# A change to a kernel

A Trainium2 kernel in raw Bass. Each change is traced through the code before it is run; then its result is given, and at the end why.

## The inputs

The reference program's inputs, by name, type and shape:

~~~text
x: float32 [4, 512, 128]
ctx_1024: float32 [4, 32, 128]
mask_Bx1xSxS2_ik1: int32 [4, 1, 512, 32]
g_xattn: float32 [4]
g_ffn: float32 [4]
L0_xattn_Wq: float32 [128, 128]
L0_xattn_bq: float32 [128]
L0_xattn_Wk: float32 [128, 128]
L0_xattn_bk: float32 [128]
L0_xattn_Wv: float32 [128, 128]
L0_xattn_bv: float32 [128]
L0_xattn_Wo: float32 [128, 128]
L0_xattn_bo: float32 [128]
L0_ffn_ln_scale: float32 [128]
L0_ffn_ln_bias: float32 [128]
L0_ffn_gate_w: float32 [8, 128]
L0_ffn_Wg: float32 [8, 128, 256]
L0_ffn_Wu: float32 [8, 128, 256]
L0_ffn_Wd: float32 [8, 256, 128]
L0_ffn_sWg: float32 [128, 256]
L0_ffn_sWu: float32 [128, 256]
L0_ffn_sWd: float32 [256, 128]
L1_xattn_ln1_g: float32 [128]
L1_xattn_ln1_b: float32 [128]
L1_xattn_ln2_g: float32 [128]
L1_xattn_ln2_b: float32 [128]
L1_xattn_Wq: float32 [128, 128]
L1_xattn_Wk: float32 [128, 128]
L1_xattn_Wv: float32 [128, 128]
L1_xattn_Wfc: float32 [128, 128]
L1_ffn_router_w: float32 [128, 8]
L1_ffn_w1: float32 [8, 128, 512]
L1_ffn_w2: float32 [8, 512, 128]
L1_ffn_bias: float32 [1, 1, 128]
L2_xattn_Wv: float32 [8, 8]
L2_xattn_Wk: float32 [8, 8]
L2_xattn_Wq: float32 [8, 8]
L2_xattn_Wout: float32 [128, 128]
L2_xattn_bout: float32 [128]
L2_ffn_router_w: float32 [8, 128]
L2_ffn_expert_bias: float32 [8]
L2_ffn_w1: float32 [8, 256, 128]
L2_ffn_w3: float32 [8, 256, 128]
L2_ffn_w2: float32 [8, 128, 256]
L2_ffn_sw1: float32 [2, 256, 128]
L2_ffn_sw3: float32 [2, 256, 128]
L2_ffn_sw2: float32 [2, 128, 256]
L3_xattn_Wq: float32 [128, 128]
L3_xattn_bq: float32 [128]
L3_xattn_Wv: float32 [128, 128]
L3_xattn_bv: float32 [128]
L3_ffn_Wr: float32 [128, 8]
L3_ffn_W1: float32 [8, 128, 512]
L3_ffn_b1: float32 [8, 512]
L3_ffn_W2: float32 [8, 512, 128]
L3_ffn_b2: float32 [8, 128]
~~~

## The kernel

This version passes the check below. Parts that the changes do not touch are left out, as marked.

~~~python
import concourse.bass as bass
from concourse import mybir
from contextlib import ExitStack
F32 = mybir.dt.float32
BF16 = mybir.dt.bfloat16
I32 = mybir.dt.int32
U32 = mybir.dt.uint32
ALU = mybir.AluOpType
ACT = mybir.ActivationFunctionType
AX = mybir.AxisListType
P = 128
B, S, D, KEYS = 4, 512, 128, 32
TOK = B * S
NTILE = TOK // P
NG = B
GT = S // P
# ... lines 17 to 23 left out
TOPK = [2, 2, 2, 1]
# ... lines 25 to 29 left out
ROW = P + 1
NOWHERE = 2 * TOK
TILES = [(k * TOK + E * (P - 1)) // P for k in TOPK]
# ... lines 33 to 38 left out
def flamingo(nc, x_d, ctx_d, mask_d, cols_d, rows_d, attnw_d, small_d, w1_d, w2_d, b1_d, b2_d, out_d):
    ctx = ExitStack()
    with ctx:
# ... lines 42 to 45 left out
        x = sb("x", [P, NTILE, D])
        ctx_sb = sb("ctx_sb", [P, D])
        ctxn = sb("ctxn", [P, D])
# ... lines 49 to 56 left out
        tg = sb("tg", [P, 8])
        brow = sb("brow", [P, P])
        bo_rows = sb("bo_rows", [P, 2, P], BF16)
        w1 = [sb("w1_0", [P, E + 1, WIDE]), sb("w1_1", [P, E, WIDE]), sb("w1_2", [P, E + 2, WIDE])]
        w2 = [sb("w2_0", [P, E * 4, D]), sb("w2_1", [P, E * 4, D]), sb("w2_2", [P, (E + 2) * 2, D])]
# ... lines 62 to 68 left out
        v3 = sb("v3", [KEYS, B, D])
        xn = sb("xn", [P, GT, D])
# ... lines 71 to 76 left out
        xn2 = sb("xn2", [P, GT, D])
# ... lines 78 to 95 left out
        pay = sb("pay", [P, 2, NTILE, ROW])
# ... lines 97 to 101 left out
        wts = sb("wts", [P, NTILE, 2])
        picks = sb("picks", [P, NG, GT, 2, E], BF16)
# ... lines 104 to 106 left out
        gsum = sb("gsum", [P, NG, 2, E], BF16)
# ... lines 108 to 137 left out
        before = sb("before", [P, P], BF16)
# ... lines 139 to 150 left out
        unused = sb("unused", [P, 1])
        bank = [ctx.enter_context(nc.psum_tensor(f"bank{i}", [P, 512], F32)) for i in range(8)]
        slots = nc.dram_tensor("slots", [E * REGION, ROW], F32, kind="Internal").ap()
        slots1 = nc.dram_tensor("slots1", [SEG * CAP, ROW], F32, kind="Internal").ap()
        result = nc.dram_tensor("result", [2 * TOK, D], F32, kind="Internal").ap()
        C = {n: cols[:, i:i + 1] for i, n in enumerate(
            ["bq0", "bk0", "ln1_g", "ln1_b", "ln2_g", "ln2_b", "ffn_g", "ffn_b", "bq3", "bv3"])}
        router = [cols[:, 10 + E * l:10 + E * (l + 1)] for l in range(LAYERS)]
        R = {n: i * P for i, n in enumerate(["bv0", "bo0", "bo2", "bv3", "ffn1"])}
        ebias = rows[:, 5 * P:5 * P + E]
        gates = rows[:, 5 * P + E:5 * P + E + 8]
        WQ = [attnw[:, 0, :], attnw[:, 4, :], blockw[:, 0, :], attnw[:, 9, :]]
        WK = [attnw[:, 1, :], attnw[:, 5, :], blockw[:, 1, :], attnw[:, 10, :]]
        WV = [attnw[:, 2, :], attnw[:, 6, :], blockw[:, 2, :], attnw[:, 10, :]]
        WO = [attnw[:, 3, :], attnw[:, 7, :], attnw[:, 8, :], None]
        SCALE = [HD ** -0.5, HD ** -0.5, D ** -0.5, 1.0]
        ld_ctx = sem("ld_ctx")
        ld_x = sem("ld_x")
        ld_more_x = sem("ld_more_x")
        ld_small = sem("ld_small")
        ld_attn = sem("ld_attn")
        ld_mask = sem("ld_mask")
        ld_heads = sem("ld_heads")
        ld_w = [sem(f"ld_w{l}") for l in range(LAYERS)]
        zero_done = sem("zero_done")
        const = sem("const")
        blk_done = sem("blk_done")
# ... lines 178 to 191 stand in the diff
        padded = sem("padded")
        filled = [sem(f"filled{q}") for q in range(RING)]
        put = [sem(f"put{q}") for q in range(RING)]
        back = [sem(f"back{g}") for g in range(NG)]
        back_half = sem("back_half")
        out_done = sem("out_done")
        def grown(per_layer, l):
            return sum(per_layer[:l])
        PRE = [TILES[0], 0, TILES[2], 0]
        STAGED = [TILES[0], 0, TILES[2], TILES[3]]
        def tile_base(l, counts=TILES):
            return grown(counts, l)
        def ring_base(l, q, n=RING):
            return 16 * sum(len(range(q, TILES[i], n)) for i in range(l))
        def g_at(l, g):
            return l * NG + g
        def n_at(l, n):
            return l * NTILE + n
        PERIOD = [4, 4, 4, 3]
        AT = [dict(combine=-8, stats=-8, scale=-5, tokens=-3, context_T=-8, context=-7, queries=-2,
                   context_stat=1, context_root=2, context_norm=3, context_nT=5, stats_r=7, scale_r=7,
                   tokens_r=10, logits=10, pick=11, ranks=12, scatter=12,
                   place=13, next_context=18),
              dict(combine=-9, stats=-7.5, scale=-7, tokens=-4, queries=-3, stats_r=7,
                   scale_r=8, tokens_r=10, logits=10, pick=11, ranks=11, scatter=11, place=12, next_context=18),
              dict(combine=-9, stats=-7, scale=-6, tokens=-5, queries=-4, stats_r=7, scale_r=8, tokens_r=9,
# ... lines 218 to 223 stand in the diff
        FIRST_PART = [20, 0, 24, 0]
        AHEAD = [4, 0, 2, 0]
        LATE_AT = [[], [], [-12] * 4 + [-11] * 3 + [-6] * 2 + [-5], []]
        def parts_of(l, groups):
            parts = []
            for g in groups:
                parts += [(g, i) for i in range(2 * NSH[l])]
                if g > groups[0]:
                    parts.insert(len(parts) - 2 * NSH[l] + 1, (g - 1, 2 * NSH[l]))
            return parts + [(groups[-1], 2 * NSH[l])] if len(groups) else parts
        def shared_parts(l):
            return parts_of(l, range(AHEAD[l])) if NSH[l] else []
        def late_parts(l):
            return parts_of(l, range(AHEAD[l], NG)) if NSH[l] and AHEAD[l] < NG else []
        def shared_slot(l, g):
            return 2 * (g % 2) if NSH[l] == 1 else 0
        def last_step(l):
            return int(max(AT[l]["place"], AT[l]["scatter"] + 3) + 0.5) + PERIOD[l] * (NG - 1)
        def walk(l, tile, pieces, part=None):
            for s in range(int(min(AT[l].values())) - 1, last_step(l) + 1):
                for now in (s - 0.5, s):
                    if now == s:
                        tile(l, s)
                    for distance, groups, piece in pieces:
                        g, rest = divmod(now - distance, PERIOD[l])
                        if rest == 0 and g in groups:
                            piece(l, int(g))
                if part is not None and l and NSH[l - 1]:
                    for at, (g, i) in zip(LATE_AT[l - 1], late_parts(l - 1)):
                        if at == s:
# ... lines 254 to 264 left out
        def numbers(engine, table, start, n, top):
            return nc.values_load_multi_w_load_instructions(
                table[0:1, bass.ds(start, n) if not isinstance(start, int) else slice(start, start + n)],
# ... lines 268 to 278 left out
        def _(sp):
# ... lines 280 to 284 left out
            sp.dma_start(rows[:], rows_d.to_broadcast([P, 5 * P + 16])).then_inc(ld_small, 16)
# ... lines 286 to 291 left out
            sp.dma_start(slots1.rearrange("(t p) d -> p t d", p=P),
                         zeros[:].unsqueeze(1).to_broadcast([P, SEG * CAP // P, ROW])).then_inc(zero_done, 16)
# ... lines 294 to 298 left out
            for l in range(LAYERS):
                src = slots1 if l == 1 else slots
                if l != 1:
                    npad = sum(1 for i in range(l + 1) if i != 1)
# ... lines 303 to 308 left out
                sp.wait_ge(scat[l], 16 * TOPK[l] * NTILE)
# ... lines 310 to 327 left out
                for k in range(TOPK[l]):
                    sp.dma_start(pay[:, k, 0:GT // 2, 0:D],
                                 result[k * TOK:k * TOK + S // 2, :].rearrange("(t p) d -> p t d", p=P)).then_inc(back_half, 16)
                for k in range(TOPK[l]):
                    sp.dma_start(pay[:, k, GT // 2:GT, 0:D],
                                 result[k * TOK + S // 2:k * TOK + S, :].rearrange("(t p) d -> p t d", p=P)).then_inc(back[0], 16)
                for g in range(1, NG):
                    for k in range(TOPK[l]):
                        r0 = k * TOK + g * S
                        sp.dma_start(pay[:, k, g * GT:(g + 1) * GT, 0:D],
                                     result[r0:r0 + S, :].rearrange("(t p) d -> p t d", p=P)).then_inc(back[g], 16)
                if l == 0:
                    sp.dma_start(w1[3][:, 0:E], w1_d[3]).then_inc(ld_w[3], 16)
                    sp.wait_ge(Z["s_y"], NG)
                    sp.dma_start(w2[3][:, 0:4 * E], w2_d[3]).then_inc(ld_w[3], 16)
                if l == 1:
                    sp.dma_start(b1[:], b1_d).then_inc(ld_w[3], 16)
                    sp.dma_start(b2, b2_d.to_broadcast([P, E * D])).then_inc(ld_w[3], 16)
            for g in range(NG):
# ... lines 347 to 349 left out
            sp.wait_ge(out_done, 16 * NG)
        @block.gpsimd
        def _(pool):
# ... lines 353 to 372 left out
            pool.iota(pay[:, :, :, D], [[TOK, 2], [P, NTILE]], base=0, channel_multiplier=1, allow_small_or_imprecise_dtypes=True)
# ... lines 374 to 394 left out
            def own(instruction):
                selfs[0] += 1
                instruction.then_inc(Z["p_self"], 1)
                pool.wait_ge(Z["p_self"], selfs[0])
            def roots(lo, hi, done):
                own(pool.tensor_tensor(rstd[:, lo:hi], spread[:, lo:hi], minus_half[:, lo:hi], ALU.pow))
                pool.tensor_tensor(shift[:, lo:hi], away_from[:, lo:hi], rstd[:, lo:hi],
                                   ALU.mult).then_inc(done, 1)
            def root(l, g):
                pool.wait_ge(Z["a_stat"], g_at(l, g) + 1)
                if g_at(l, g):
                    pool.wait_ge(Z["a_sc"], g_at(l, g))
                roots(0, GT, Z["a_root"])
            def root_routed(l, g):
                pool.wait_ge(Z["r_stat"], g_at(l, g) + 1)
                if g_at(l, g):
                    pool.wait_ge(Z["r_sc"], g_at(l, g))
                roots(GT, 2 * GT, Z["r_root"])
                if l == 0:
                    pool.wait_ge(Z["r_spread"], g + 1)
                    if g:
                        pool.wait_ge(Z["r_pick"], g)
                    own(pool.tensor_tensor(rstd_twice[:], spread_twice[:], minus_half[:, 0:GT], ALU.pow))
                    own(pool.tensor_tensor(again[:], spread[:, GT:], rstd[:, GT:], ALU.mult))
                    pool.tensor_tensor(again[:], again[:], rstd_twice[:], ALU.mult).then_inc(Z["r_again"], 1)
            def scatter_rows(k, half):
                def scatter(l, g):
                    if k >= TOPK[l]:
                        return
                    pool.wait_ge(Z["r_pos"], g_at(l, g) + 1)
                    if k == 1:
                        pool.wait_ge(Z["r_rows"], g_at(l, g) + 1)
                    if l == 1 and g == 0 and k == half == 0:
                        pool.wait_ge(zero_done, 16)
                    for t in range(g * GT + half * GT // 2, g * GT + (half + 1) * GT // 2):
                        pool.indirect_dma_start(
                            out=(slots1 if l == 1 else slots)[:, :],
                            out_offset=bass.IndirectOffsetOnAxis(ap=pos[:, t, k:k + 1], axis=0),
# ... lines 433 to 445 stand in the diff
                      for k in range(TOPK[l]) for half in range(2)]])
                base = tile_base(l)
                for s in range(TILES[l]):
                    pool.wait_ge(Z["t_ysb"], s + (base + 1))
                    pool.wait_ge(Z["t_id"], s + (base + 1))
                    pool.sem_inc(Z["t_go"], 1)
                    pool.indirect_dma_start(
                        out=result[:, :], out_offset=bass.IndirectOffsetOnAxis(ap=row[:, s % TURN:s % TURN + 1], axis=0),
                        in_=ysb[:, s % RING, :], in_offset=None,
                        bounds_check=2 * TOK - 1, oob_is_err=False).then_inc(put[s % RING], 16)
        @block.tensor
        def _(pe):
            pe.wait_ge(const, 2)
            def context(l, g=0):
                src = ctxTn if l == 1 else ctxT
                out = bank[5]
                if l == 0:
                    pe.wait_ge(Z["c_T"], 1)
                    pe.wait_ge(ld_small, 16 * 3)
                    pe.matmul(out[:, 3 * P:3 * P + E], C["ffn_b"].to_broadcast([P, P]), router[0], start=True, stop=True)
                if l == 1:
                    pe.wait_ge(ld_attn, 16)
                if l == 2:
                    pe.wait_ge(blk_done, 1)
                pe.matmul(out[:, 0:P], WK[l], src[:], start=True, stop=True).then_inc(Z["c_k"], 1)
                if l < 3:
                    for b in range(B):
# ... lines 473 to 493 left out
            def transpose_tokens(l, g):
                if l in (1, 2) and g == 0:
                    pe.wait_ge(back[0], 16 * sum(TOPK[:l]))
                    for i in range(WARM_UP):
                        pe.matmul(bank[0][:].rearrange("p (t n) -> p t n", t=GT), onesb[:],
                                  onesb[:].unsqueeze(1).to_broadcast([P, GT, P]), start=True, stop=True)
# ... lines 500 to 503 left out
            def queries(l, g):
# ... lines 505 to 508 left out
            def tile(l, s):
# ... lines 510 to 530 left out
                if 0 <= s + 1 < NTILE:
# ... lines 532 to 537 left out
                    if n == 0 and l == 1:
                        pe.wait_ge(Z["s_x"], NG)
# ... lines 540 to 561 left out
            def scores3(l, g):
                pe.wait_ge(Z["a_qT"], g_at(l, g) + 1)
                pe.wait_ge(Z["a_sub"], n_at(3, g))
                if g == 0:
                    pe.wait_ge(Z["s_x"], 2 * NG)
# ... lines 567 to 583 left out
            def transpose_routed(l, g):
# ... lines 585 to 591 left out
                for t in range(GT):
                    last = pe.transpose(bank[1][:, t * P:(t + 1) * P], pay[:, 0, g * GT + t, 0:D], ident[:])
# ... lines 594 to 604 left out
            def ranks(l, g):
# ... lines 606 to 609 left out
                def add(out, w, counts, n, start=False, stop=False):
                    if l == 1:
                        return pe.matmul(out, w[:], counts.to_broadcast([P, n, 2, E]), start=start, stop=stop)
                    for k in range(TOPK[l]):
                        last = pe.matmul(out, w[:], counts[:, :, k:k + 1, :].to_broadcast([P, n, 2, E]),
                                         start=start and k == 0, stop=stop and k == TOPK[l] - 1)
                    return last
                pe.matmul(out, onesb[:], row_base[l == 1][:].unsqueeze(1).to_broadcast([P, GT, 2, E]), start=True, stop=False)
                for u in range(g):
                    add(out, onesb, gsum[:, u:u + 1], GT)
                for t in range(GT - 1):
                    add(out[:, t + 1:], onesb, picks[:, g, t:t + 1], GT - 1 - t)
                last = add(out, before, picks[:, g], GT, stop=True)
                if g == NG - 1:
                    total = bank[BANK_R[l][2]][:, GT * SEG:(GT + 1) * SEG].rearrange("p (t k e) -> p t k e", t=1, k=2)
                    for u in range(g):
                        add(total, onesb, gsum[:, u:u + 1], 1, start=u == 0)
                    for t in range(GT):
                        last = add(total, onesb, picks[:, g, t:t + 1], 1, stop=t == GT - 1)
# ... lines 629 to 636 left out
            def shared(l, g, i):
                n = 2 * (NG * grown(NSH, l) + NSH[l] * g) + i
                if i < 2 * NSH[l]:
# ... lines 640 to 643 left out
                    if n >= 2:
                        pe.wait_ge(Z["s_act"], n - 1)
                    pe.matmul(bank[2 + c][:], w1[l][:, E + j, c * P:(c + 1) * P], xfT[:, g * S:(g + 1) * S],
                              start=True, stop=True)
                    pe.matmul(bank[4 + c][:], w1[l][:, E + j, (2 + c) * P:(3 + c) * P], xfT[:, g * S:(g + 1) * S],
                              start=True, stop=True).then_inc(Z["s_h"], 1)
                    return
                pe.wait_ge(Z["s_act"], n)
                pe.wait_ge(Z["a_x"], n_at(l, NTILE))
                m = (0 if l == 0 else NG) + g
                if m >= 2:
                    pe.wait_ge(Z["s_x"], m - 1)
# ... lines 656 to 662 left out
                last.then_inc(Z["s_y"], 1)
            def experts(l):
# ... lines 665 to 669 left out
                def transpose_x(k):
                    q = k % RING
                    pe.wait_ge(filled[q], 16 * (k // RING + 1) + ring_base(l, q))
                    pe.transpose(bank[k % 2][:, 0:P], xg[:, q, 0:D], ident[:]).then_inc(Z["t_x"], 1)
# ... lines 674 to 679 left out
                    for c in range(WIDE // P):
                        last = pe.matmul(bank[2 + p][:, c * P:(c + 1) * P], weights[:, c * P:(c + 1) * P], xgT[:, p, :],
                                         start=True, stop=True)
                    last.then_inc(Z["t_h"], 1)
                def second(k, e):
                    pe.wait_ge(Z["t_hid"], k + (base + 1))
                    if l == 1 and k == 0:
                        pe.wait_ge(Z["c_blk"], l + 2)
                    if k >= 2:
                        pe.wait_ge(Z["t_ysb"], k + (base - 1))
                    for c in range(nf):
                        last = pe.matmul(bank[6 + k % 2][:, 0:D], hid[:, k % 2, c * P:(c + 1) * P],
                                         w2f[:, bass.ds(e * (nf * D) + c * D, D)], start=c == 0, stop=c == nf - 1)
                    last.then_inc(Z["t_y"], 1)
                n = TILES[l]
                def step(k, e):
                    if k < n:
                        transpose_x(k)
                    if 0 <= k - 1 < n:
                        first(k - 1, e[k - 1])
                    if 0 <= k - 2 < n:
                        second(k - 2, e[k - 2])
                steps(n, step, (mybir.EngineType.PE, l))
            for l in range(LAYERS):
                three = GROUPS if l == 3 else ()
                at = AT[l]
                walk(l, tile, [
# ... lines 707 to 714 stand in the diff
                    (at["ranks"], GROUPS, ranks)], shared)
                pe.wait_ge(ld_w[l], 16 * (4 if l == 3 else 2))
                rest_of_parts(l, shared, spread_tables)
                pe.wait_ge(Z["m_tab"], l + 1)
                experts(l)
        @block.scalar
        def _(act):
            act.wait_ge(const, 1)
            def preload(function):
                act.activation(unused[:], zeros[:, 0:1], function)
                act.drain()
            def context(l, g=0):
                src = bank[5]
                if l == 0:
                    act.wait_ge(ld_small, 16 * 3)
                    act.activation(tg[:], gates, ACT.Tanh).then_inc(tg_done, 1)
                act.wait_ge(Z["c_k"], l + 1)
                if l in (0, 3):
                    act.activation(kT[:], src[:, 0:P], ACT.Identity,
                                   bias=C["bk0" if l == 0 else "bv3"]).then_inc(Z["c_kT"], 1)
                else:
                    act.copy(kT[:], src[:, 0:P]).then_inc(Z["c_kT"], 1)
            def repeat_keys(i, keys):
                act.drain()
                for b in range(B):
                    last = act.copy(ctxR[:, i, b], keys[:, b * KEYS:(b + 1) * KEYS].unsqueeze(1)
                                    .to_broadcast([P, HC, KEYS]))
# ... lines 742 to 747 left out
            def context_nT(l, g):
                act.wait_ge(Z["c_t"], 2)
                act.activation(ctxTn[:], bank[1][:, 0:P], ACT.Identity, bias=C["ln1_b"], scale=C["ln1_g"])
# ... lines 751 to 753 left out
            def scale(dst, src, lo, done):
                for t in range(GT):
                    last = act.activation(dst(t), src(t), ACT.Identity, bias=shift[:, lo + t:lo + t + 1],
                                          scale=rstd[:, lo + t:lo + t + 1])
                last.then_inc(done, 1)
            def scale_tokens(l, g):
                act.wait_ge(Z["a_root"], g_at(l, g) + 1)
                if g_at(l, g):
                    act.wait_ge(Z["a_xt"], g_at(l, g))
                scale(lambda t: xn[:, t, :], lambda t: x[:, g * GT + t, :], 0, Z["a_sc"])
            def scale_routed(l, g):
                act.wait_ge(Z["r_root"], g_at(l, g) + 1)
                scale(lambda t: pay[:, 0, g * GT + t, 0:D], lambda t: x[:, g * GT + t, :], GT, Z["r_sc"])
            def copy_tokens(l, g):
# ... lines 768 to 770 left out
                if l == 1:
                    act.activation(xT[:], bank[0][:], ACT.Identity, bias=C["ln2_b"], scale=C["ln2_g"]).then_inc(Z["a_xT"], 1)
                else:
                    act.copy(xT[:], bank[0][:]).then_inc(Z["a_xT"], 1)
            def copy_queries(l, g):
# ... lines 776 to 781 left out
            def tile(l, s):
# ... lines 783 to 790 left out
                if 0 <= s < NTILE:
                    act.wait_ge(Z["a_sub"], n_at(l, s) + 1)
                    act.activation(prob[:, s % 2], prob[:, s % 2], ACT.Exp, scale=SCALE[l]).then_inc(Z["a_exp"], 1)
# ... lines 794 to 806 left out
            def copy_routed(l, g):
                act.wait_ge(Z["r_xt"], g_at(l, g) + 1)
                act.copy(xfT[:, g * S:(g + 1) * S], bank[1][:]).then_inc(Z["r_xT"], 1)
                if TOPK[l] == 2:
                    act.wait_ge(Z["r_sc"], g_at(l, g) + 1)
                    act.copy(pay[:, 1, g * GT:(g + 1) * GT, 0:D],
                             pay[:, 0, g * GT:(g + 1) * GT, 0:D]).then_inc(Z["r_rows"], 1)
# ... lines 814 to 816 left out
            def shared(l, g, i):
                if i < 2 * NSH[l]:
                    n, c = 2 * (NG * grown(NSH, l) + NSH[l] * g) + i, i % 2
                    act.wait_ge(Z["s_h"], n + 1)
                    if n >= 2:
                        act.wait_ge(Z["s_act"], n - 1)
                    act.activation(gat[:, c, :], bank[2 + c][:], ACT.Silu).then_inc(Z["s_gate"], 1)
# ... lines 824 to 830 left out
                    act.copy(xgT[:, k % 2, :], bank[k % 2][:, 0:P]).then_inc(Z["t_xT"], 1)
                def function(k, e):
                    p = k % 2
                    act.wait_ge(Z["t_h"], k + (base + 1))
                    if l in (0, 2):
                        act.activation(pre[:, p, 0:256], bank[2 + p][:, 0:256], ACT.Silu).then_inc(Z["t_pre"], 1)
                        return
                    if k >= 2:
                        act.wait_ge(Z["t_y"], k + (base - 1))
                    if l == 1:
                        act.activation(hid[:, p, :], bank[2 + p][:], ACT.Gelu_apprx_tanh).then_inc(Z["t_hid"], 1)
                        return
                    for c in range(nf):
                        last = act.activation(hid[:, p, c * P:(c + 1) * P], bank[2 + p][:, c * P:(c + 1) * P], ACT.Gelu,
                                              bias=b1[:, bass.ds(e * nf + c, 1)])
                    last.then_inc(Z["t_hid"], 1)
                n = TILES[l]
                def step(k, e):
                    if k < n:
                        copy_x(k)
                    if 0 <= k - 1 < n:
                        function(k - 1, e.get(k - 1))
                steps(n, step, (mybir.EngineType.Activation, l) if l == 3 else None)
            for l in range(LAYERS):
                three = GROUPS if l == 3 else ()
                at = AT[l]
                walk(l, tile, [
# ... lines 858 to 866 stand in the diff
                exp_logits(l)
                if l in (1, 3):
                    preload(ACT.Gelu_apprx_tanh if l == 1 else ACT.Gelu)
                rest_of_parts(l, shared)
                if l == 3:
                    act.wait_ge(Z["m_tab"], l + 1)
                    act.wait_ge(ld_w[3], 16 * 4)
                experts(l)
                if l < 2:
                    preload(ACT.Exp)
        @block.vector
        def _(dve):
            dve.wait_ge(const, 2)
            def before_root(lo, hi, done, twice=False):
                dve.drain()
                dve.tensor_scalar(away_from[:, lo:hi], mv[:, lo:hi, 0], -1.0, None, ALU.mult)
                if twice:
                    last = dve.tensor_scalar(spread[:, lo:hi], mv[:, lo:hi, 1], 1 + EPS, EPS * EPS, ALU.mult, ALU.add)
                else:
                    last = dve.tensor_scalar(spread[:, lo:hi], mv[:, lo:hi, 1], EPS, None, ALU.add)
                last.then_inc(done, 1)
            def statistics(g, lo, done, twice=False):
                dve.drain()
                for t in range(GT):
                    dve.bn_stats(stat[:, lo + t, :], x[:, g * GT + t, :])
                dve.drain()
                for t in range(GT):
                    dve.bn_aggr(mv[:, lo + t, :], stat[:, lo + t, :])
                before_root(lo, lo + GT, done, twice)
# ... lines 896 to 901 stand in the diff
            def stats_routed(l, g):
                if g_at(l, g):
                    dve.wait_ge(Z["r_root"], g_at(l, g))
                if l == 0 and g:
                    dve.wait_ge(Z["r_again"], g)
                elif l == 1 and g == 0:
                    dve.wait_ge(Z["r_again"], NG)
                statistics(g, GT, Z["r_stat"])
                if l == 0:
                    dve.tensor_scalar(spread_twice[:], mv[:, GT:, 1], 1 + EPS, EPS * EPS, ALU.mult,
                                      ALU.add).then_inc(Z["r_spread"], 1)
            def prepare(l, g):
                dve.wait_ge(ld_mask, 16)
                dve.tensor_scalar(maskT[:], mask_i, 0.0, -1e20, ALU.is_equal, ALU.mult)
                dve.wait_ge(tg_done, 1)
                dve.tensor_scalar(brow[:], rows[:, R["ffn1"]:R["ffn1"] + P], tg[:, 5:6], None, ALU.mult)
            def bias_rows(i, name):
                dve.drain()
                dve.tensor_scalar(bo_left[:, 0], rows[:, R[name]:R[name] + P], 1.0 / KEYS, None, ALU.mult)
                dve.drain()
                for c in range(HC - 1):
                    dve.tensor_copy(bo_parts[:, c], bo_left[:, c])
                    dve.drain()
                    if c + 1 < HC - 1:
                        dve.tensor_tensor(bo_left[:, c + 1], bo_left[:, c], bo_parts[:, c], ALU.subtract)
                    if c == 0:
                        last = dve.tensor_scalar(bo_rows[:, i], bo_parts[:, 0], chunkmask[:, 0:1], None, ALU.mult)
                    else:
                        last = dve.scalar_tensor_tensor(bo_rows[:, i], bo_parts[:, c], chunkmask[:, c:c + 1], bo_rows[:, i],
                                                        ALU.mult, ALU.add)
# ... lines 932 to 949 left out
            def context(l, g=0):
                if l == 0:
                    dve.tensor_copy(vblk[:, :, :, HC * HD:VW].rearrange("p b c j -> p (b c) j"),
                                    chunkmask[:].unsqueeze(1).to_broadcast([P, B * NC, HC]))
                if l == 2:
                    dve.wait_ge(ld_heads, 16 * HEADS)
                    for i in range(3):
                        last = dve.tensor_tensor(blockw[:, i, :].rearrange("p (h e) -> p h e", h=HEADS),
                                                 small[:, i, :].unsqueeze(1).to_broadcast([P, HEADS, HD]),
                                                 headmask[:].unsqueeze(2).to_broadcast([P, HEADS, HD]), ALU.mult)
                    last.then_inc(blk_done, 1)
                if l < 3:
# ... lines 962 to 964 left out
                    for b in range(B):
                        dve.tensor_tensor(kblk[:, b],
                                          kT[:, b * KEYS:(b + 1) * KEYS].unsqueeze(1).to_broadcast([P, HEADS, KEYS]),
                                          headmask[:].unsqueeze(2).to_broadcast([P, HEADS, KEYS]), ALU.mult)
                    dve.wait_ge(Z["c_v"], l + 1)
                    for b in range(B):
                        last = dve.tensor_tensor(
                            vblk[:, b, :, 0:HC * HD].rearrange("p c (j d) -> p c j d", j=HC),
                            bank[6][:, b * P:(b + 1) * P].rearrange("p (c j d) -> p c j d", c=NC, j=HC),
                            chunkmask[:].unsqueeze(1).unsqueeze(3).to_broadcast([P, NC, HC, HD]), ALU.mult)
# ... lines 975 to 981 left out
            def tile(l, s):
                if l == 3:
                    return
                if 0 <= s - 4 < NTILE:
                    dve.wait_ge(Z["a_pr"], n_at(l, s - 4) + 1)
                    dve.scalar_tensor_tensor(x[:, s - 4, :], bank[7][:, 0:P], tg[:, l:l + 1], x[:, s - 4, :],
                                             ALU.mult, ALU.add).then_inc(Z["a_x"], 1)
# ... lines 989 to 1001 left out
                if norm:
                    if M >= 2:
                        dve.wait_ge(Z["a_ot"], M - 1)
                    dve.tensor_tensor(o[:, p, :].rearrange("p (c j d) -> p c j d", c=NC, j=HC),
                                      pv[:, :, 0:HC * HD].rearrange("p c (j d) -> p c j d", j=HC),
                                      rinv[:, p, :].rearrange("p (c j) -> p c j", c=NC).unsqueeze(3)
                                      .to_broadcast([P, NC, HC, HD]), ALU.mult).then_inc(Z["a_o"], 1)
                if soft:
                    if N >= 2:
                        dve.wait_ge(Z["a_pt"], N - 1)
                    dve.tensor_tensor(prob[:, s % 2], sc, mx[:, s % 2, :].unsqueeze(2).to_broadcast([P, HEADS, KEYS]),
                                      ALU.subtract).then_inc(Z["a_sub"], 1)
            def soft3(l, g):
# ... lines 1015 to 1019 left out
                dve.tensor_tensor(prob[:, 0, 0:GT, :], sc, mx[:, 0, 0:GT].unsqueeze(2).to_broadcast([P, GT, KEYS]),
                                  ALU.subtract).then_inc(Z["a_sub"], 1)
            def norm3(l, g):
                dve.wait_ge(Z["a_exp"], n_at(3, g) + 1)
                dve.tensor_reduce(rinv[:, 0, 0:GT], prob[:, 0, 0:GT, :], AX.X, ALU.add)
# ... lines 1025 to 1027 left out
                dve.tensor_tensor(prob[:, 0, 0:GT, :], prob[:, 0, 0:GT, :],
                                  rinv[:, 1, 0:GT].unsqueeze(2).to_broadcast([P, GT, KEYS]),
                                  ALU.mult).then_inc(Z["a_o"], 1)
            def into_x3(l, g):
                dve.wait_ge(Z["a_pr"], n_at(3, g) + 1)
                xs = x[:, g * GT:(g + 1) * GT].rearrange("p t d -> p (t d)")
                dve.scalar_tensor_tensor(xs, bank[6][:], tg[:, 3:4], xs, ALU.mult, ALU.add).then_inc(Z["a_x"], 1)
            def pick(l, g):
                dve.wait_ge(Z["r_lg"], g_at(l, g) + 1)
                lg = bank[BANK_R[l][1]][:, 0:GT * E].rearrange("p (t e) -> p t e", t=GT)
                if l == 0:
                    dve.wait_ge(Z["r_again"], g + 1)
                    for t in range(GT):
                        dve.scalar_tensor_tensor(lgs[:, t], lg[:, t], again[:, t:t + 1], router0_b[:], ALU.mult, ALU.add)
                if l == 2:
                    dve.tensor_tensor(lgs, lg, ebias.unsqueeze(1).to_broadcast([P, GT, E]), ALU.add)
# ... lines 1044 to 1052 left out
                dve.tensor_tensor(picks[:, g], iota_e[:].unsqueeze(1).unsqueeze(1).to_broadcast([P, GT, 2, E]),
                                  topi[:, :, 0:2].unsqueeze(3).to_broadcast([P, GT, 2, E]),
                                  ALU.is_equal).then_inc(Z["r_pick"], 1)
            def place_rows(l, g):
                dve.wait_ge(Z["r_rank"], g_at(l, g) + 1)
                rk = bank[BANK_R[l][2]][:, 0:GT * SEG].rearrange("p (t k e) -> p t k e", t=GT, k=2)
                if l == 1:
                    dve.tensor_tensor(place[:], rk, limit[:].unsqueeze(1).to_broadcast([P, GT, 2, E]), ALU.is_ge)
                    dve.drain()
                    dve.scalar_tensor_tensor(place[:], place[:], float(NOWHERE), rk, ALU.mult, ALU.add)
                    dve.drain()
                    rk = place[:]
                dve.tensor_tensor(place[:], rk, picks[:, g], ALU.mult)
                with nc.allow_low_precision(reason="counts up to 4, and whole numbers below 2 ** 24"):
                    dve.tensor_reduce(gsum[:, g].rearrange("p k e -> p (k e)"),
                                      picks[:, g].rearrange("p t k e -> p (k e) t"), AX.X, ALU.add)
                    dve.drain()
                    dve.tensor_reduce(pos[:, g * GT:(g + 1) * GT, :], place[:], AX.X, ALU.add).then_inc(Z["r_pos"], 1)
            def weights(l):
                dve.wait_ge(Z["r_ex"], l + 1)
                if l == 2:
                    dve.tensor_tensor(sums[:], ex[:, :, 0], ex[:, :, 1], ALU.add)
                else:
                    dve.tensor_reduce(sums[:], ex[:], AX.X, ALU.add)
                if l == 1:
                    dve.tensor_scalar(kept[:], pos[:], float(NOWHERE), None, ALU.is_lt)
                dve.drain()
                dve.reciprocal(over[:], sums[:])
                dve.drain()
                dve.tensor_tensor(wts[:], ex[:, :, 0:2], over[:].unsqueeze(2).to_broadcast([P, NTILE, 2]), ALU.mult)
                dve.drain()
                if l == 0:
                    dve.tensor_tensor(sums[:], wts[:, :, 0], wts[:, :, 1], ALU.add)
                    dve.drain()
                    dve.tensor_scalar(sums[:], sums[:], EPS, None, ALU.add)
                    dve.drain()
                    dve.reciprocal(over[:], sums[:])
                    dve.drain()
                    dve.tensor_tensor(wts[:], wts[:], over[:].unsqueeze(2).to_broadcast([P, NTILE, 2]), ALU.mult)
                    dve.drain()
# ... lines 1093 to 1099 stand in the diff
                if l == 1:
                    dve.tensor_copy(count[:], bank[1][:, GT * SEG:(GT + 1) * SEG])
                    dve.drain()
                    n = TILES[1]
                    dve.tensor_tensor(valid[:, 0:n].rearrange("p (e k j) -> p e k j", e=E, k=2),
                                      count[:].rearrange("p (k e) -> p e k", k=2).unsqueeze(3).to_broadcast([P, E, 2, CAP // P]),
                                      seg_at[:].rearrange("p (e k j) -> p e k j", e=E, k=2), ALU.is_gt)
                    dve.drain()
                    dve.tensor_scalar(away[:, 0:n], valid[:, 0:n], -float(NOWHERE), float(NOWHERE), ALU.mult,
                                      ALU.add).then_inc(Z["m_tab"], 1)
                    dve.drain()
                    return
                n = TILES[l]
                cnt = count[:, 0:E]
                dve.tensor_copy(cnt, bank[BANK_R[l][2]][:, GT * SEG:GT * SEG + E])
                dve.drain()
                dve.tensor_tensor(pad_f[:], cnt, region0[:], ALU.add)
                dve.tensor_tensor(cmp1[:], cnt.unsqueeze(2).to_broadcast([P, E, NTILE]),
                                  slot128[:].unsqueeze(1).to_broadcast([P, E, NTILE]), ALU.is_gt)
                dve.drain()
                dve.tensor_copy(pad_r[:], pad_f[0:1, :]).then_inc(Z["m_pad"], 1)
                dve.tensor_reduce(ntil[:], cmp1[:], AX.X, ALU.add)
                dve.drain()
                dve.tensor_tensor(cmp2[:], upper[:], ntil[:].unsqueeze(1).to_broadcast([P, E, E]), ALU.mult)
                dve.drain()
                dve.tensor_reduce(cum[:], cmp2[:], AX.X, ALU.add)
                dve.drain()
# ... lines 1127 to 1130 left out
                dve.tensor_reduce(te[:], ge_in[:], AX.X, ALU.add)
                dve.tensor_tensor(tw[:], ge_in[:], ntil[:], ALU.mult)
                dve.drain()
                dve.tensor_reduce(tb[:], tw[:], AX.X, ALU.add)
# ... lines 1135 to 1141 left out
                dve.tensor_reduce(tn[:], tw[:], AX.X, ALU.add)
# ... lines 1143 to 1145 left out
                dve.scalar_tensor_tensor(start[:], te[:], float(REGION // P), tb[:], ALU.mult, ALU.add)
                dve.scalar_tensor_tensor(fill[:], tb[:], -float(P), tn[:], ALU.mult, ALU.add)
# ... lines 1148 to 1158 left out
                dve.tensor_scalar(away[:, 0:n], valid[:, 0:n], -float(NOWHERE), float(NOWHERE), ALU.mult, ALU.add)
                dve.drain()
            def shared(l, g, i):
                m = (0 if l == 0 else NG) + g
                if i < 2 * NSH[l]:
                    n, c = 2 * (NG * grown(NSH, l) + NSH[l] * g) + i, i % 2
                    dve.wait_ge(Z["s_gate"], n + 1)
                    free = m - 1 if l == 0 else m
                    if free > 0:
                        dve.wait_ge(Z["s_y"], free)
                    dve.tensor_tensor(hsh[:, shared_slot(l, g) + i, :], gat[:, c, :], bank[4 + c][:], ALU.mult).then_inc(Z["s_act"], 1)
                    return
                dve.wait_ge(Z["s_y"], m + 1)
                xs = x[:, g * GT:(g + 1) * GT].rearrange("p t d -> p (t d)")
                dve.scalar_tensor_tensor(xs, bank[6 + g % 2][:], tg[:, 4 + l:5 + l], xs, ALU.mult,
                                         ALU.add).then_inc(Z["s_x"], 1)
            def experts(l):
# ... lines 1176 to 1179 left out
                def ids(k):
                    q, i = k % RING, k % TURN
                    dve.wait_ge(filled[q], 16 * (k // RING + 1) + ring_base(l, q))
                    dve.scalar_tensor_tensor(row[:, i:i + 1], xg[:, q, D:D + 1], valid[:, k:k + 1],
                                             away[:, k:k + 1], ALU.mult, ALU.add).then_inc(Z["t_id"], 1)
# ... lines 1185 to 1193 left out
                def copy_y(k, e):
# ... lines 1195 to 1198 left out
                    if l == 3:
                        dve.tensor_tensor(ysb[:, q, :], bank[6 + p][:, 0:D], b2[:, bass.ds(e * D, D)], ALU.add).then_inc(Z["t_ysb"], 1)
                    else:
                        dve.tensor_copy(ysb[:, q, :], bank[6 + p][:, 0:D]).then_inc(Z["t_ysb"], 1)
# ... lines 1203 to 1206 left out
                        ids(k)
                    if l in (0, 2) and 0 <= k - 1 < n:
                        gate_up(k - 1)
                    if 0 <= k - 2 < n:
                        copy_y(k - 2, e.get(k - 2))
                steps(n, step, (mybir.EngineType.DVE, l) if l != 1 else None)
                weights(l)
            def combine(l, g):
                parts = [(back_half, 0, GT // 2), (back[0], GT // 2, GT)] if g == 0 else [(back[g], g * GT, (g + 1) * GT)]
                for landed, t0, t1 in parts:
                    dve.wait_ge(landed, 16 * sum(TOPK[:l + 1]))
                    dve.drain()
                    for k in range(TOPK[l]):
                        for t in range(t0, t1):
                            last = dve.scalar_tensor_tensor(x[:, t, :], pay[:, k, t, 0:D], wts[:, t, k:k + 1], x[:, t, :],
                                                            ALU.mult, ALU.add)
                        dve.drain()
                if l == 1:
                    xs = x[:, g * GT:(g + 1) * GT]
                    dve.tensor_tensor(xs, xs, brow[:].unsqueeze(1).to_broadcast([P, GT, D]), ALU.add)
                    dve.drain()
                if l == LAYERS - 1:
                    last.then_inc(Z["x_done"], 1)
            def combine_last(l, g):
                combine(l - 1, g)
            for l in range(LAYERS):
                three = GROUPS if l == 3 else ()
# ... lines 1234 to 1241 stand in the diff
                    (at["stats_r"], GROUPS, stats_routed),
                    (at["pick"], GROUPS, pick),
                    (at["place"], GROUPS, place_rows)], shared)
                if l == 3:
                    dve.wait_ge(ld_w[3], 16 * 4)
                tables(l)
                rest_of_parts(l, shared)
                experts(l)
            for g in range(NG):
                combine(LAYERS - 1, g)
def kernel(**inputs):
    import numpy as np
    import concourse.bacc as bacc
    from concourse.bass_utils import run_bass_kernel_spmd
    a = {k: np.asarray(v) for k, v in inputs.items()}
    c = np.ascontiguousarray
    def columns(*names):
        return [a[n].reshape(P, 1) for n in names]
    def wide(*parts):
        return c(np.concatenate(parts, axis=2).transpose(1, 0, 2))
    def tall(w):
        e, f, d = w.shape
        return c(w.reshape(e, f // P, P, d).transpose(2, 0, 1, 3).reshape(P, e * (f // P), d))
    def stack(*ws):
        return np.concatenate([w if w.ndim == 3 else w[None] for w in ws], axis=0)
    cols = c(np.concatenate(columns("L0_xattn_bq", "L0_xattn_bk", "L1_xattn_ln1_g", "L1_xattn_ln1_b", "L1_xattn_ln2_g",
                                    "L1_xattn_ln2_b", "L0_ffn_ln_scale", "L0_ffn_ln_bias", "L3_xattn_bq", "L3_xattn_bv")
# ... lines 1269 to 1282 left out
    arrays = {"x": c(a["x"].reshape(TOK, D)), "ctx": c(a["ctx_1024"].reshape(B * KEYS, D)),
# ... lines 1284 to 1289 left out
    out = nc.dram_tensor("out_0", (TOK, D), F32, kind="ExternalOutput").ap()
# ... lines 1291 to 1293 left out
    return got.results[0]["out_0"].reshape(B, S, D)
~~~

## The check

Each version is built for the chip and then run in the instruction-level simulator with its race detector on. The run must end, and the outputs must be finite and agree with the reference within bounds. A version can fail by a data race, a semaphore race, a deadlock, NaN or inf, wrong values, a read of memory that it has not written, or a refusal by the build. The simulator fills memory that was never written with NaN and refuses most reads of bytes that still belong to an earlier tile.

## Change 1, to the kernel above

~~~diff
--- before.py
+++ after.py
@@ -178,14 +178,14 @@
         tg_done = sem("tg_done")
         names = [
             "c_stat", "c_root", "c_norm", "c_t", "c_T", "c_k", "c_kT", "c_v", "c_blk",
-            "a_stat", "a_root", "r_stat", "r_root", "r_again", "r_spread", "p_self",
+            "a_stat", "a_root", "r_stat", "r_root", "r_again", "r_spread", "p_self", "p_x",
             "a_sc", "a_xt", "a_xT", "a_q", "a_qT",
             "a_s", "a_sub", "a_exp", "a_pt", "a_pT", "a_pv", "a_o", "a_ot", "a_oT", "a_pr", "a_x",
             "x_done",
             "r_sc", "r_rows", "r_xt", "r_xT", "r_lg", "r_pick", "r_rank", "r_pos", "r_top",
             "r_ex",
             "m_pad", "m_diag", "m_row", "m_tab",
-            "s_h", "s_gate", "s_act", "s_y", "s_x",
+            "s_h", "s_gate", "s_act", "s_y", "s_x", "wts",
             "bo_rows", "t_x", "t_xT", "t_w", "t_h", "t_pre", "t_hid", "t_y", "t_ysb", "t_id", "t_go"]
         Z = {n: sem(n) for n in names}
         scat = [sem(f"scat{l}") for l in range(LAYERS)]
@@ -218,6 +218,7 @@
                    logits=10, pick=11, ranks=12, scatter=12, place=13, next_context=20),
               dict(combine=-11.5, stats=-11.5, scale=-6, tokens=-5, queries=-5, stats_r=4, scale_r=5, tokens_r=7,
                    logits=8, pick=9, ranks=9, place=10, scatter=11)]
+        LATER = 1
         BANK_R = [(1, 1, 1), (1, 1, 1), (1, 1, 1), (1, 3, 5)]
         GROUPS = range(NG)
         NSH = [1, 0, 2, 0]
@@ -433,13 +434,27 @@
                             in_=pay[:, k, t, :], in_offset=None,
                             bounds_check=(SEG * CAP if l == 1 else E * REGION) - 1, oob_is_err=False).then_inc(scat[l], 16)
                 return scatter
+            def combine_last(l, g):
+                pool.wait_ge(back[g], 16 * sum(TOPK[:l]))
+                pool.wait_ge(Z["wts"], l)
+                ts = slice(g * GT, (g + 1) * GT)
+                xs = x[:, ts]
+                y = [pay[:, k, ts, 0:D] for k in range(2)]
+                for k in range(2):
+                    last = pool.tensor_tensor(y[k], y[k], wts[:, ts, k:k + 1].to_broadcast([P, GT, D]), ALU.mult)
+                own(last)
+                if l == 2:
+                    pool.tensor_tensor(xs, xs, brow[:].unsqueeze(1).to_broadcast([P, GT, D]), ALU.add)
+                own(pool.tensor_tensor(y[0], y[0], y[1], ALU.add))
+                pool.tensor_tensor(xs, xs, y[0], ALU.add).then_inc(Z["p_x"], 1)
             def context(l, g):
                 pool.wait_ge(Z["c_stat"], 1)
                 roots(GT, GT + 1, Z["c_root"])
             for l in range(LAYERS):
                 at = AT[l]
                 walk(l, lambda l, s: None, [
-                    (at["stats"], GROUPS, root),
+                    (at["combine"] + LATER, GROUPS[1:] if l else (), combine_last),
+                    (at["stats"], (0,), root), (at["stats"] + LATER, GROUPS[1:], root),
                     *([(at["context_root"], (0,), context)] if l == 0 else []),
                     (at["stats_r"], GROUPS, root_routed),
                     *[(at["scatter"] + 2 * k + half, GROUPS, scatter_rows(k, half))
@@ -707,8 +722,8 @@
                     *([(at["context_T"], (0,), context_T), (at["context"], (0,), context),
                        (at["context_nT"], (0,), context_nT)] if l == 0 else []),
                     (at["next_context"] if l < 3 else 0, (0,) if l < 3 else (), next_context),
-                    (at["tokens"], GROUPS, transpose_tokens),
-                    (at["queries"], GROUPS, queries),
+                    (at["tokens"], (0,), transpose_tokens), (at["tokens"] + LATER, GROUPS[1:], transpose_tokens),
+                    (at["queries"], (0,), queries), (at["queries"] + LATER, GROUPS[1:], queries),
                     (0, three, scores3), (2, three, transpose3), (3, three, values3),
                     (at["tokens_r"], GROUPS, transpose_routed),
                     (at["logits"], GROUPS, logits),
@@ -858,9 +873,9 @@
                     *([(at["context_T"], (0,), context_T), (at["context"], (0,), context),
                        (at["context_nT"], (0,), context_nT)] if l == 0 else []),
                     (at["next_context"] if l < 3 else 0, (0,) if l < 3 else (), next_context),
-                    (at["scale"], GROUPS, scale_tokens),
-                    (at["tokens"], GROUPS, copy_tokens),
-                    (at["queries"], GROUPS, copy_queries),
+                    (at["scale"], (0,), scale_tokens), (at["scale"] + LATER, GROUPS[1:], scale_tokens),
+                    (at["tokens"], (0,), copy_tokens), (at["tokens"] + LATER, GROUPS[1:], copy_tokens),
+                    (at["queries"], (0,), copy_queries), (at["queries"] + LATER, GROUPS[1:], copy_queries),
                     (0, three, exp3), (2, three, copy3),
                     (at["scale_r"], GROUPS, scale_routed),
                     (at["tokens_r"], GROUPS, copy_routed)], shared)
@@ -896,6 +911,8 @@
             def stats(l, g):
                 if g_at(l, g):
                     dve.wait_ge(Z["a_root"], g_at(l, g))
+                if l and g:
+                    dve.wait_ge(Z["p_x"], (l - 1) * (NG - 1) + g)
                 if l == 0 and g < 2:
                     dve.wait_ge((ld_x, ld_more_x)[g], 16)
                 statistics(g, 0, Z["a_stat"], l == 1)
@@ -1093,7 +1110,7 @@
                 if l == 1:
                     dve.tensor_tensor(wts[:], wts[:], kept[:], ALU.mult)
                     dve.drain()
-                dve.tensor_scalar(wts[:], wts[:], tg[:, 4 + l:5 + l], None, ALU.mult)
+                dve.tensor_scalar(wts[:], wts[:], tg[:, 4 + l:5 + l], None, ALU.mult).then_inc(Z["wts"], 1)
             def tables(l):
                 dve.tensor_tensor(ex[:], top[:], top[:, :, 0:1].to_broadcast([P, NTILE, 8]),
                                   ALU.subtract).then_inc(Z["r_top"], 1)
@@ -1234,8 +1251,8 @@
                 at = AT[l]
                 walk(l, tile, [
                     (0, three, soft3), (1, three, norm3), (4, three, into_x3),
-                    (at["combine"], GROUPS if l else (), combine_last),
-                    (at["stats"], GROUPS, stats),
+                    (at["combine"], (0,) if l else (), combine_last),
+                    (at["stats"], (0,), stats), (at["stats"] + LATER, GROUPS[1:], stats),
                     *([(at["context"], (0,), context), (at["context_stat"], (0,), context_stat),
                        (at["context_norm"], (0,), context_norm), (4, (0,), prepare), (6, (0,), more_bias)] if l == 0 else []),
                     (at["next_context"] if l < 3 else 0, (0,) if l < 3 else (), next_context),
~~~

### Trace

1. The hunks in order.
   - Names: two semaphores, `p_x` and `wts`.
   - `LATER = 1`, a constant offset.
   - Pool: a new `combine_last` that multiplies `pay` in place by `wts`, adds `brow` at l == 2 and adds into `x`. It is placed for groups 1 to 3 of layers 1 to 3. `root` for groups 1 to 3 moves by LATER.
   - PE: `transpose_tokens` and `queries` for groups 1 to 3 move by LATER.
   - ACT: `scale_tokens`, `copy_tokens` and `copy_queries` move likewise.
   - DVE `stats`: a wait on `p_x`.
   - DVE `weights`: its last instruction increments `wts`.
   - DVE walk: `combine_last` keeps only group 0, and `stats` for groups 1 to 3 moves by LATER.

2. Counts of the new semaphores. `weights(l)` runs once per layer, so `wts` reads 1 after layer 0. Pool in layer l waits for `Z["wts"]` at l, that is 1, 2, 3. `p_x` gets three increments per layer. DVE waits for `(l - 1) * (NG - 1) + g`, which is 1, 2, 3 in layer 1 and 7, 8, 9 in layer 3. Both counts fit.

3. Operands of the Pool arithmetic. `pay`, `wts`, `x` and `brow` come from `sb(...)`, and no PSUM operand appears, so the Trainium skill's rule that GpSimd cannot touch PSUM is kept. `TOPK[:3]` is all 2, so `range(2)` names slots the layer before filled. Column D of `pay`, with the row ids, is outside `0:D`.

4. Does Pool read its own results too early? The k = 1 product is followed by `own(last)`, and the k = 0 product is earlier on the same queue. The page on GPSIMD warns only about a core reading partitions that another core wrote. These operands match partition for partition, and each core runs its share in order. The `brow` addition precedes the owned `y[0] + y[1]`, so it too is finished before the last addition.

5. Can ACT overwrite `pay` too early? `scale_routed(l, g)` waits for `r_root`, which Pool issues in `root_routed` at 7 + 4g in layers 1 and 2. That follows `combine_last(l, g)` in Pool's order, and DVE's `stats(l, g)` has waited for `p_x` besides. Closed by `act.wait_ge(Z["r_root"], ...)`.

6. Do late shared parts of layer 2 collide with Pool on `x` in layer 3? The late list is (2,0) to (2,3), (3,0), (2,4), (3,1), (3,2), (3,3), (3,4), at steps -12 four times, -11 three times, -6 twice, -5. DVE writes `x` of group 2 at -11 and of group 3 at -5. Pool combines group g at -11.5 + 1 + 3g: -7.5, -4.5, -1.5. Before group 2, Pool passes `root(3, 1)`, which waits for `a_stat` from DVE's `stats` at -7.5, behind a `dve.drain()` and after the write at -11. Before group 3 it passes `root(3, 2)`, whose `stats` stands at -4.5, after -5. Both are ordered.

7. Pool and DVE in layer 1. Pool combines group 1 at -9 + 1 + 4 = -4, and DVE's `stats(1, 1)` is at -7.5 + 1 + 4 = -2.5. `root(1, 1)` is at -2.5 after the combine in Pool's order. Group 3 gives 4 and 5.5, before `stats_r` group 0 at 7. No cycle comes from these.

8. The moved attention pieces against `tile`. In `walk`, at `now == s` the call `tile(l, s)` comes first, and only then the loop `for distance, groups, piece in pieces`. On PE, `tile` has the block `if 0 <= s + 1 < NTILE`, which works one tile ahead. DVE at step s subtracts from the scores of tile s (`prob[:, s % 2], sc, ...` then `a_sub`), and ACT exponentiates tile s in the same step, so the ahead block on PE is the scores of tile s + 1. Its lines 532 to 537 are left out.

9. Queries against that block, layer by layer, with GT = 4 tiles to a group. Group 1 starts at tile 4, whose scores PE issues in `tile(l, 3)`. Layer 1: queries at -3 + 1 + 4 = 2, before 3. Layer 2: -4 + 1 + 4 = 1, before 3. Layer 3 uses `scores3` at 3g, and queries at -5 + 1 + 3g = 3g - 4, before it.

10. Layer 0: `queries=-2`, so group 1 moves from 2 to -2 + 1 + 4 = 3. LATER carries no condition on l. At step 3, `tile(0, 3)` is issued first and `queries(0, 1)` after it. So the scores of tile 4 stand in PE's stream before the matmuls that make group 1's queries. Before the change, queries at 2 stood between `tile(0, 2)`, which does tile 3, and `tile(0, 3)`; that was the last legal integer place.

11. What happens there? The scores need the query copy, `a_qT`, of group 1. `scores3` shows the form: `pe.wait_ge(Z["a_qT"], g_at(l, g) + 1)`. For tile 4 in layer 0 that would be `a_qT` at 2. It comes from ACT's `copy_queries(0, 1)`, which copies what PE's `queries(0, 1)` writes. That instruction stands behind the wait on PE's in-order instruction stream. PE waits for ACT, and ACT for PE: a cycle on every schedule.

12. ACT's own order repeats it: `copy_queries(0, 1)` is at 3, after ACT's `tile(0, 3)`, which waits only for `a_sub` of tile 3. So ACT can reach the copy, but its input never arrives. Does any other piece make the queries earlier? PE's table lists `queries` only at `at["queries"]` for group 0 and the LATER place for `GROUPS[1:]`. The cycle stays.

13. The other layer 0 moves: `stats` at -8 + 1 + 4 = -3, `scale` at 0, `tokens` at 2, in their own order. They do not break the chain by themselves.

14. Weighing: the Pool combine, the riskiest new access, is ordered by `wts`, `back` and `a_stat`. The layer 0 query placement is fatal whatever the timing. The wait itself lies in unprinted lines. With the wait of the printed form, PE stops in layer 0 at step 3. The forecast is a deadlock.

Verdict before the run: it deadlocks (chance of passing: 6 in 100).

### Result

The version deadlocked.

~~~text
DeadlockException: Deadlock detected!
simulate(): machine quiescent with 9 timeline(s) still parked — deadlock:
  Core 0: PE waits for ACT, ACT waits for PE.
  Core 0: PE is stuck at I-2926 (EventSemaphore, just before kernel.py:556): a_qT (Sem136) is 1 and must be >= 2. ACT I-8279 (Activation, kernel.py:793) would add 1, but comes 1 instruction after I-8277, where ACT is stuck; 14 more instructions would add to it.
  Core 0: ACT is stuck at I-8277 (TensorCopy, kernel.py:814): a_ot (Sem144) is 1 and must be >= 2. PE I-2936 (Matmult, kernel.py:576) would add 1, but comes 8 instructions after I-2926, where PE is stuck; 46 more instructions would add to it.
  Core 0: DVE is stuck at I-10439 (Reciprocal, kernel.py:1011): a_pv (Sem142) is 2 and must be >= 3. PE I-2933 (Matmult, kernel.py:568) would add 1, but comes 6 instructions after I-2926, where PE is stuck; 45 more instructions would add to it.
  Core 0: SP is stuck at I-93 (TensorLoad, kernel.py:267): m_pad (Sem159) is 0 and must be >= 1. DVE I-10808 (TensorCopy, kernel.py:1137) would add 1, but comes 279 instructions after I-10439, where DVE is stuck; 2 more instructions would add to it.
  Core 0: PL is stuck at I-1390 (EventSemaphore, just before kernel.py:401): a_stat (Sem124) is 3 and must be >= 4. DVE I-10475 (TensorScalarPtr, kernel.py:901) would add 1, but comes 25 instructions after I-10439, 
~~~

## Trying a fix

Steps 10 and 11 found it: `a_qT` is 1 and PE needs 2, with ACT's increment behind `a_ot`, itself PE's later work. The message also parks ACT before the copy, contrary to step 12. The repair must put layer 0's group 1 queries before `tile(0, 3)`; layer 0 combines nothing.

~~~diff
--- before.py
+++ after.py
@@ -219,5 +219,5 @@
               dict(combine=-11.5, stats=-11.5, scale=-6, tokens=-5, queries=-5, stats_r=4, scale_r=5, tokens_r=7,
                    logits=8, pick=9, ranks=9, place=10, scatter=11)]
-        LATER = 1
+        LATER = [0, 1, 1, 1]
         BANK_R = [(1, 1, 1), (1, 1, 1), (1, 1, 1), (1, 3, 5)]
         GROUPS = range(NG)
@@ -454,6 +454,6 @@
                 at = AT[l]
                 walk(l, lambda l, s: None, [
-                    (at["combine"] + LATER, GROUPS[1:] if l else (), combine_last),
-                    (at["stats"], (0,), root), (at["stats"] + LATER, GROUPS[1:], root),
+                    (at["combine"] + LATER[l], GROUPS[1:] if l else (), combine_last),
+                    (at["stats"], (0,), root), (at["stats"] + LATER[l], GROUPS[1:], root),
                     *([(at["context_root"], (0,), context)] if l == 0 else []),
                     (at["stats_r"], GROUPS, root_routed),
@@ -723,6 +723,6 @@
                        (at["context_nT"], (0,), context_nT)] if l == 0 else []),
                     (at["next_context"] if l < 3 else 0, (0,) if l < 3 else (), next_context),
-                    (at["tokens"], (0,), transpose_tokens), (at["tokens"] + LATER, GROUPS[1:], transpose_tokens),
-                    (at["queries"], (0,), queries), (at["queries"] + LATER, GROUPS[1:], queries),
+                    (at["tokens"], (0,), transpose_tokens), (at["tokens"] + LATER[l], GROUPS[1:], transpose_tokens),
+                    (at["queries"], (0,), queries), (at["queries"] + LATER[l], GROUPS[1:], queries),
                     (0, three, scores3), (2, three, transpose3), (3, three, values3),
                     (at["tokens_r"], GROUPS, transpose_routed),
@@ -874,7 +874,7 @@
                        (at["context_nT"], (0,), context_nT)] if l == 0 else []),
                     (at["next_context"] if l < 3 else 0, (0,) if l < 3 else (), next_context),
-                    (at["scale"], (0,), scale_tokens), (at["scale"] + LATER, GROUPS[1:], scale_tokens),
-                    (at["tokens"], (0,), copy_tokens), (at["tokens"] + LATER, GROUPS[1:], copy_tokens),
-                    (at["queries"], (0,), copy_queries), (at["queries"] + LATER, GROUPS[1:], copy_queries),
+                    (at["scale"], (0,), scale_tokens), (at["scale"] + LATER[l], GROUPS[1:], scale_tokens),
+                    (at["tokens"], (0,), copy_tokens), (at["tokens"] + LATER[l], GROUPS[1:], copy_tokens),
+                    (at["queries"], (0,), copy_queries), (at["queries"] + LATER[l], GROUPS[1:], copy_queries),
                     (0, three, exp3), (2, three, copy3),
                     (at["scale_r"], GROUPS, scale_routed),
@@ -1253,5 +1253,5 @@
                     (0, three, soft3), (1, three, norm3), (4, three, into_x3),
                     (at["combine"], (0,) if l else (), combine_last),
-                    (at["stats"], (0,), stats), (at["stats"] + LATER, GROUPS[1:], stats),
+                    (at["stats"], (0,), stats), (at["stats"] + LATER[l], GROUPS[1:], stats),
                     *([(at["context"], (0,), context), (at["context_stat"], (0,), context_stat),
                        (at["context_norm"], (0,), context_norm), (4, (0,), prepare), (6, (0,), more_bias)] if l == 0 else []),
~~~

Layer 0 returns to its passing order on every engine: `queries(0, 1)` stands at 2, ahead of `tile(0, 3)`. Layers 1 to 3 keep the later places and the Pool combine; their group 1 queries stand at 2, 1 and -1, early enough. No count or space changes. What remains is a fault that the deadlock hid, such as a race on `x` or `pay` in the first Pool combine. The `wts`, `back` and `p_x` waits appear to cover it. Chance of passing: 80 in 100.

The patched version passed the check.

The run confirms that layer 0's old places remove the deadlock and that Pool's combine passes with the moved pieces of layers 1 to 3; the patched version was not run on a chip. The patch cures the fault, adding no wait. It gives up the later places of groups 1 to 3 in layer 0, whose walk has no combine piece. Restoring `stats`, `root`, `scale` and `tokens` there was not tested apart from `queries`.

## Why change 1 failed

Steps 8 to 11 and the try have the cause right. The rule is from `walk`: `tile(l, s)` runs before the pieces of step s, so the work of PE on which the wait in its lookahead depends, here through ACT's copy, must stand before it in PE's stream. The first kernel kept layer 0's group 1 queries at step 2, which protected it.

A chip would be harmed too: each engine runs its own stream, and the debugging page of the Trainium skill names unsatisfiable semaphore waits as a cause of hangs.

The trace in hindsight. The forecast was right. Steps 8 to 11 decided it. PE's wait lay in left-out lines and was inferred from `scores3`; the message confirms it.

Step 12 is false where it says that ACT's `tile(0, 3)` "waits only for `a_sub` of tile 3" and that "ACT can reach the copy": ACT is stuck at I-8277, before I-8279, waiting for `a_ot` to reach 2. The cycle closes through that wait as well as through the order of PE's queries.

Step 13 is not contradicted, but the other moves of layer 0 were not run alone.

Steps 2 to 7, on Pool's combine, are supported by the patched version: it passed with that code in place, and in it only the placing changed, by `LATER[l]`, which is still 1 in layers 1 to 3.

To carry over. When a piece of a software-pipelined walk is moved, recompute its step in each layer that the move reaches, and see that it still stands before any wait on the same engine that depends on it, including a wait in a lookahead for a later tile.
